# A change to a kernel

A Trainium2 kernel in raw Bass. Each change is traced through the code before it is run; then its result is given, and at the end why.

## The inputs

The reference program's inputs, by name, type and shape:

~~~text
x: float32 [8, 112, 512]
ctx_2048: float32 [8, 375, 512]
L0_xattn_q_w: float32 [512, 512]
L0_xattn_q_b: float32 [512]
L0_xattn_k_w: float32 [512, 512]
L0_xattn_k_b: float32 [512]
L0_xattn_v_w: float32 [512, 512]
L0_xattn_v_b: float32 [512]
L0_xattn_k_img_w: float32 [512, 512]
L0_xattn_k_img_b: float32 [512]
L0_xattn_v_img_w: float32 [512, 512]
L0_xattn_v_img_b: float32 [512]
L0_xattn_o_w: float32 [512, 512]
L0_xattn_o_b: float32 [512]
L0_xattn_norm_q_w: float32 [512]
L0_xattn_norm_k_w: float32 [512]
L0_xattn_norm_k_img_w: float32 [512]
L0_ffn_W1: float32 [8, 512, 1024]
L0_ffn_b1: float32 [8, 1024]
L0_ffn_W2: float32 [8, 1024, 1024]
L0_ffn_b2: float32 [8, 1024]
L0_ffn_W3: float32 [8, 1024, 512]
L0_ffn_b3: float32 [8, 512]
L0_ffn_Wg: float32 [512, 8]
L0_ffn_bg: float32 [8]
~~~

## The kernel

This version passes the check below. Parts that the changes do not touch are left out, as marked.

~~~python
from contextlib import ExitStack
import concourse.bass as bass
from concourse import mybir
F32 = mybir.dt.float32
F32R = mybir.dt.float32r
U32 = mybir.dt.uint32
I32 = mybir.dt.int32
ALU = mybir.AluOpType
ACT = mybir.ActivationFunctionType
AX = mybir.AxisListType
P = 128
B, L, D = 8, 112, 512
NC = D // P
NH, HD = 16, 32
IMG, KEYS = 257, 375
TXT = KEYS - IMG
IMGE = IMG + 1
KT = 3
TAIL = KEYS - 2 * P
KP = KEYS + 1
TOK = L + KEYS
E, H = 8, 1024
T = B * L
BLOCK = 256
MAX_BLOCKS = (2 * T - E) // BLOCK + E
REGION = 9 * P
ROW = 528
FAR = 4096
PIECE = 2048
PIECES = 8
LN_EPS, RMS_EPS = 1e-5, 1e-6
WQ, WKI, WK, WVI, WV, WO = range(6)
V_QB, V_KB, V_KIB, V_VB, V_VIB, V_NQ, V_NK, V_NKI = range(8)
BIG = ("k0", "k1", "kt", "o", "qt", "k2", "k3", "v0", "v1", "v2")
FILL = {0: [("k0", 0, 4)], 1: [("k1", 0, 4)], 2: [("kt", 0, 2)], 3: [("kt", 2, 4)], 4: [("o", 0, 2), ("kx", 0, 1)],
        5: [("o", 2, 3), ("xT", 0, 1), ("o", 3, 4)], 6: [("qt", 0, 2)], 7: [("qt", 2, 4)], 8: [("k2", 0, 4), ("q", 0, 1)], 9: [("k3", 0, 4)],
        10: [("v0", 0, 2)], 11: [("v0", 2, 4), ("ms", 0, 1)], 12: [("v1", 0, 2)], 13: [("rb", 0, 1), ("v1", 2, 4)],
        14: [("v2", 0, 2)], 15: [("v2", 2, 4)]}
# ... lines 39 to 46 stand in the diff
LAG = 2
FIRST, LAST, DONE = 0, B - 1, B
def tile_use(name, b):
# ... lines 50 to 56 stand in the diff
    return g % 2, g // 2
FULL = -(-T // BLOCK)
PARTS = (slice(0, IMGE), slice(IMG, KEYS))
FILLS = BLOCK // P
def cross_attention_moe(nc, x, ctxT, ctx_last, wT, vecs, o_b, wg, bg, experts, b12, b3, out):
    with ExitStack() as ctx:
# ... lines 63 to 66 left out
        def sem(name):
            return ctx.enter_context(nc.semaphore(name))
        slots_d = nc.dram_tensor("slots_d", (E * REGION, ROW), F32).ap()
        rows_out = out.rearrange("b l d -> (b l) d")
        vlast_d = nc.dram_tensor("vlast_d", (B, D), F32).ap()
        w2 = sb("w2", [P, 12 * PIECE], F32R)
        c2 = sb("c2", [P, 2 * NC * (IMGE + TAIL)], F32R)
        scr = sb("scr", [P, 14304])
        kq = sb("kq", [P, 4 * KP + 2 * NC * L], F32R)
        xb, xn, xr, x1 = sb("xb", [P, D]), sb("xn", [P, D]), sb("xr", [P, D]), sb("x1", [P, D])
        rows = sb("rows", [P, 2, ROW])
# ... lines 78 to 84 left out
        obr = sb("obr", [P, D])
        wgs, bgr = sb("wgs", [P, NC, E]), sb("bgr", [P, E])
        b12s = sb("b12s", [P, E, 16])
        pidx, lneps, mhalf = sb("pidx", [P, 1]), sb("lneps", [P, 1]), sb("mhalf", [P, 4])
        st1, mv1, ve1, rs1 = sb("st1", [P, 6]), sb("mv1", [P, 2]), sb("ve1", [P, 1]), sb("rs1", [P, 1])
        st2, mv2, ve2, rs2 = sb("st2", [P, 6]), sb("mv2", [P, 2]), sb("ve2", [P, 1]), sb("rs2", [P, 1])
        msb, rr = sb("msb", [P, 4]), sb("rr", [P, 4])
        nmax, sums = sb("nmax", [P, 2, 4, 2]), sb("sums", [P, 2, 4, 2])
        rsum, af = sb("rsum", [P, 2, 4, 2]), sb("af", [P, L])
# ... lines 94 to 100 stand in the diff
            return scr[:, off[0] - n:off[0]]
        kn, vn = [None, None], [None, None]
# ... lines 103 to 106 left out
        cr = part(NC * KEYS).rearrange("p (c k) -> p c k", c=NC)
# ... lines 108 to 113 left out
        probs_at = off[0]
        probs = part(4 * KT * P).rearrange("p (s k) -> p s k", s=4)
# ... lines 116 to 122 stand in the diff
        halves = c2[:, :].rearrange("p (i n) -> p i n", i=2)
        cH, cL = ((halves[:, i, 0:NC * IMGE].rearrange("p (c k) -> p c k", c=NC),
# ... lines 125 to 144 left out
        before = scr[:, 384:384 + 16 * E].rearrange("p (j e) -> p j e", e=E)
# ... lines 146 to 155 left out
        EH = [w2[:, i * PIECE:(i + 1) * PIECE] for i in range(4)]
        EL = [w2[:, (4 + i) * PIECE:(5 + i) * PIECE] for i in range(4)]
# ... lines 158 to 165 left out
        pvb = psum("pvb", [P, 512])
        hid = [tiles[:, 0, :], tiles[:, 1, :], ptb[:, :], pvb[:, :]]
# ... lines 168 to 174 stand in the diff
            "squares", "xT_mm", "kx_mm", "q_mm", "ms_mm", "rb_mm", "xT_read", "kx_read", "q_read", "ms_read", "rb_read", "sum_a", "sum_b", "r_done", "rms_done", "q_done", "k_done", "qh_done", "ql_done", "kh_done", "kl_done",
            "s_ready", "max_done", "exp_done", "inverted", "normal_img", "normal_txt", "t_ready", "pt_done",
# ... lines 177 to 179 left out
            "share_set", "gathered", "row_done", "added",
            "eh_done", "el_done", "y_piece", "hid_ready", "gel_done", "hh_done", "hl_done",
# ... lines 182 to 188 stand in the diff
        def taken(eng, name, b):
            bank, cnt = tile_use(name, b)
# ... lines 191 to 240 stand in the diff
                    sp.wait_ge(S["k_done"], NC * B)
                    for pc in range(3):
                        sp.dma_start(raw[pc], experts[0, pc]).then_inc(raw_in[pc], 16)
                if has_tail(b):
                    taken(sp, "o", b)
                    sp.dma_start(out[b - 1], x1[0:L, :]).then_inc(S["x1_stored"], 16)
                if has_heads(b):
                    if has_tail(b):
                        sp.wait_ge(S["gate_ready"], b)
                    sp.dma_start(xr[0:L, :], x[b]).then_inc(S["xr_in"], 16)
            bodies(body)
            sp.wait_ge(S["pv_ready"], NC * B)
# ... lines 253 to 278 left out
                    sp.sem_inc(S["held"], 1)
            for slot in range(3):
                sp.wait_ge(raw_in[slot], 16 * 2 * (used + 1))
                sp.sem_inc(S["held"], 1)
            for name, value in (("xs_in", 16 * (used + 1)), ("xT_ready", used + 1), ("el_done", PIECES * used + 3),
                                ("hl_done", 16 * used + 4), ("added", 32 * used)):
                sp.wait_ge(S[name], value)
                sp.sem_inc(S["held"], 1)
            sp.wait_ge(raw_in[3], 16 * 2 * (used + 1))
            sp.sem_inc(S["held"], 1)
            sp.wait_ge(S["b3_in"], 16 * (used + 1))
            sp.sem_inc(S["held"], 1)
        @block.gpsimd
        def _(pool):
            pool.iota(iota[:, :], [[1, P]], base=0, channel_multiplier=0, allow_small_or_imprecise_dtypes=True)
            pool.iota(pidx[:, :], [[1, 1]], base=0, channel_multiplier=1, allow_small_or_imprecise_dtypes=True)
# ... lines 295 to 304 stand in the diff
            pool.tensor_copy(rows[:, 1, D:D + 1].bitcast(U32), far[:, :]).then_inc(S["zeroed"], 1)
            def rstd(b_count, mv, ve, rs, tag):
                pool.wait_ge(S[tag + "_mv"], b_count)
                pool.tensor_tensor(ve[0:L, :], mv[0:L, 1:2], lneps[0:L, :], ALU.add).then_inc(S[tag + "_var"], 1)
                pool.wait_ge(S[tag + "_var"], b_count)
                pool.tensor_tensor(rs[0:L, :], ve[0:L, :], mhalf[0:L, 0:1], ALU.pow).then_inc(S[tag + "_rstd"], 1)
            def square(name, b, p):
                if name in ("q", "kx"):
                    pool.wait_ge(S[name + "_read"], b + 2)
                else:
                    taken(pool, name, b)
                if name == "q":
                    to, of = sq[:, :, 0:L], qn[:, 1 - p, :, :]
                elif name == "kx":
                    to, of = sq[:, :, L + IMG:TOK], kn[1 - p][:, :, IMG:KEYS]
                else:
                    c = int(name[1])
                    to, of = sq[:, c, L:L + IMG], kn[1 - p][:, c, 0:IMG]
                pool.tensor_tensor(to, of, of, ALU.mult).then_inc(S["squares"], 1)
            def split_keys(b, p, c):
                pool.wait_ge(S["k_done"], NC * b + c + 1)
                if not (fixed(b, 0) and c < 2):
                    pool.wait_ge(S["s_ready"], NC * b + c - 1)
                pool.tensor_copy(kH[:, c % 2, :], kn[p][:, c, :]).then_inc(S["kh_done"], 1)
            def split_queries(b, p):
                pool.wait_ge(S["q_done"], b + 1)
                if not fixed(b, 0):
                    pool.wait_ge(S["s_ready"], NC * b)
                pool.tensor_copy(qH, qn[:, p, :, :]).then_inc(S["qh_done"], 1)
# ... lines 334 to 336 left out
            def split_ctx_high(n, i):
                pool.wait_ge(S["c_in"], 16 * (n + 1))
                taken(pool, ("v1", "v2")[i], n - 2)
                pool.tensor_copy(c_part(cH)[i], cr[:, :, PARTS[i]]).then_inc(S[("ch0_done", "ch1_done")[i]], 1)
# ... lines 341 to 357 left out
            def scatter(r):
                pool.wait_ge(S["slotu_done"], r + 1)
                for c in range(2):
# ... lines 361 to 375 stand in the diff
                    if h == 3 and has_tail(b):
                        attended_high(b - 1, 3)
                        if fixed(b, FIRST + 1):
                            pool.wait_ge(S["small_in"], 64)
                        pool.wait_ge(S["xr_in"], 16 * b)
                        pool.tensor_tensor(xr[0:L, :], xr[0:L, :], obr[0:L, :], ALU.add).then_inc(S["xr_ob"], 1)
                    if h == 4 and has_route(b):
                        if fixed(b, FIRST + 2):
                            pool.wait_ge(S["zero_stored"], 16 * E)
# ... lines 385 to 387 left out
                    if h == 7 and has_tail(b):
                        rstd(b, mv2, ve2, rs2, "ln2")
# ... lines 390 to 397 stand in the diff
                        split_queries(b + 1, 1 - p)
# ... lines 399 to 404 stand in the diff
            pool.wait_ge(S["zeroed"], 2)
            pool.tensor_copy(rows[:, 0, D:D + 1].bitcast(U32), far[:, :]).then_inc(S["zeroed"], 1)
            scatter(LAST)
            pool.wait_ge(S["zeroed"], 3)
            pool.wait_ge(S["fill_ready"], 1)
            for t in range(FILLS):
                for e in range(E):
                    pool.indirect_dma_start(
                        out=slots_d, out_offset=bass.IndirectOffsetOnAxis(ap=fillu[:, t, e:e + 1], axis=0),
                        in_=rows[:, 0, :], in_offset=None).then_inc(S["filled"], 16)
            pool.wait_ge(S["x1_stored"], 16 * B)
            pool.wait_ge(S["slots_done"], 1)
            used = pool.value_load(ebi[0:1, MAX_BLOCKS + 1:MAX_BLOCKS + 2], min_val=1, max_val=MAX_BLOCKS)
            for j in range(MAX_BLOCKS):
                if j < E:
                    add_block(j)
                else:
                    with pool.If(used > j):
# ... lines 423 to 438 stand in the diff
                    act.activation(xs2[:, 0, :, :], pvb[:, 0:NC * L].rearrange("p (c q) -> p c q", c=NC),
                                   ACT.Copy).then_inc(S["xh_done"], 1)
                    return
                if name == "rb":
                    act.wait_ge(S["rb_mm"], b + 2)
                    if not fixed(b, -1):
                        act.wait_ge(S["k_done"], NC * (b + 1))
                    act.activation(rms[:, :], pvb[:, 0:TOK], ACT.Copy).then_inc(S["rb_read"], 1)
                    return
                bank, cnt = tile_use(name, b)
                act.wait_ge(tile_ready[bank], cnt + 1)
                if name in ("v0", "v1", "v2"):
                    t = int(name[1])
                    rows = P if t < 2 else TAIL
                    act.activation(vn[1 - p][0:rows, t, :], tiles[0:rows, bank, :], ACT.Copy).then_inc(tile_free[bank], 1)
                if name in ("qt", "kt"):
                    rows = L if name == "qt" else TXT
                    act.activation(xn[0:rows, :], tiles[0:rows, bank, :], ACT.Copy).then_inc(tile_free[bank], 1)
                if name in ("k0", "k1", "k2", "k3"):
                    c = int(name[1])
                    bias = vec[:, V_KIB, c:c + 1]
                    act.activation(kn[1 - p][:, c, 0:IMG], tiles[:, bank, 0:IMG], ACT.Identity, bias=bias).then_inc(tile_free[bank], 1)
# ... lines 461 to 474 left out
            def take_transposed(b, h):
# ... lines 476 to 478 left out
                act.activation(probT[:, h % 8, :, :], ptb[:, 0:KT * L].rearrange("p (t q) -> p t q", t=KT),
                               ACT.Copy).then_inc(S["pt_done"], 1)
            def gate_exp(r):
                act.wait_ge(S["lg_max"], r + 1)
                act.activation(ex[0:L, :], lg[0:L, :], ACT.Exp, bias=lmax[0:L, :], accum_out=gsum[0:L, :]).then_inc(S["g_exp"], 1)
# ... lines 484 to 493 stand in the diff
                        weigh(b, p, h)
# ... lines 495 to 508 left out
                    if h == 12 and has_tail(b):
                        act.wait_ge(S["gate_in"], b)
                        act.activation(xt, pvb[:, 0:NC * L].rearrange("p (c q) -> p c q", c=NC), ACT.Copy).then_inc(S["xt_done"], 1)
# ... lines 512 to 514 left out
                        gate_exp(b - 2)
# ... lines 516 to 525 stand in the diff
                act.wait_ge(S["xT_ready"], j + 1)
                act.activation(xTH, xTb[:, :, :].rearrange("p b (c n) -> p (b c) n", n=BLOCK), ACT.Copy).then_inc(S["xTh_done"], 1)
# ... lines 528 to 531 left out
            act.wait_ge(S["small_in"], 64)
# ... lines 533 to 552 left out
        def _(dve):
# ... lines 554 to 561 stand in the diff
            dve.tensor_scalar(ids[:, :], iota[:, 0:B], float(L), pidx[:, 0:1], ALU.mult, ALU.add)
            dve.tensor_scalar(upper[:, :], iota[:, :], pidx[:, 0:1], None, ALU.is_gt).then_inc(S["nq_done"], 1)
            dve.wait_ge(S["vec_in"], 16)
            dve.tensor_scalar(nq[:, :], vec[:, V_NQ, :], float(HD) ** -0.5, None, ALU.mult).then_inc(S["nq_done"], 1)
            dve.tensor_tensor(vbias[:, :], vec[:, V_VB, :], vec[:, V_VIB, :], ALU.add).then_inc(S["vbias_done"], 1)
            def split_ctx_low(n, i):
                dve.wait_ge(S[("ch0_done", "ch1_done")[i]], n)
                dve.tensor_tensor(c_part(cL)[i], cr[:, :, PARTS[i]], c_part(cH)[i].bitcast(F32), ALU.subtract).then_inc(S["cl_done"], 1)
            def ln_stats(count, src, st, mv, tag):
                dve.bn_stats(st[0:L, :], src[0:L, :]).then_inc(S[tag + "_stats"], 1)
                dve.wait_ge(S[tag + "_stats"], count)
                dve.sem_inc(S["aggr"], 1)
                dve.bn_aggr(mv[0:L, :], st[0:L, :]).then_inc(S[tag + "_mv"], 1)
# ... lines 575 to 592 stand in the diff
                dve.scalar_tensor_tensor(k[:, IMG:KEYS], k[:, IMG:KEYS], vec[:, V_NK, c:c + 1], rms[:, L + IMG:TOK],
                                         ALU.mult, ALU.mult).then_inc(S["k_done"], 1)
            def take_o(b):
# ... lines 596 to 600 left out
                dve.tensor_tensor(x1[0:L, :], tiles[0:L, bank, :], xr[0:L, :], ALU.add).then_inc(tile_free[bank], 1)
            def take_x(b):
                dve.wait_ge(S["xh_done"], b + 2)
                dve.tensor_tensor(xs2[:, 1, :, :], pvb[:, 0:NC * L].rearrange("p (c q) -> p c q", c=NC),
                                  xs2[:, 0, :, :].bitcast(F32), ALU.subtract).then_inc(S["xT_read"], 1)
            def take_q(b, p):
                dve.wait_ge(S["q_mm"], b + 2)
                dve.tensor_tensor(qn[:, 1 - p, :, :], pvb[:, 0:NC * L].rearrange("p (c q) -> p c q", c=NC),
                                  vec[:, V_QB, :].unsqueeze(2).to_broadcast([P, NC, L]), ALU.add).then_inc(S["q_read"], 1)
            def take_kx(b, p):
                dve.wait_ge(S["kx_mm"], b + 2)
                dve.tensor_tensor(kn[1 - p][:, :, IMG:KEYS], pvb[:, 0:NC * TXT].rearrange("p (c k) -> p c k", c=NC),
                                  vec[:, V_KB, :].unsqueeze(2).to_broadcast([P, NC, TXT]), ALU.add).then_inc(S["kx_read"], 1)
            def take_ms(b):
                dve.wait_ge(S["ms_mm"], b + 2)
                dve.tensor_scalar(msb[:, :], pvb[:, 0:4], 1.0 / D, RMS_EPS, ALU.mult, ALU.add).then_inc(S["ms_read"], 1)
            def normalise_queries(b, p):
                dve.wait_ge(S["rb_read"], b + 2)
                for c in range(NC):
                    q = qn[:, 1 - p, c, :]
                    last = dve.scalar_tensor_tensor(q, q, nq[:, c:c + 1], rms[:, 0:L], ALU.mult, ALU.mult)
                last.then_inc(S["q_done"], 1)
            def add_squares(b, i):
                dve.wait_ge(S["squares"], (NC + 2) * (b + 2) - 1 + i)
                dve.tensor_tensor(sq[:, i, :], sq[:, i, :], sq[:, i + 2, :], ALU.add).then_inc(S["sum_a"], 1)
            def add_sums(b):
                dve.wait_ge(S["sum_a"], 2 * (b + 2))
                dve.tensor_tensor(sq[:, 0, :], sq[:, 0, :], sq[:, 1, :], ALU.add).then_inc(S["sum_b"], 1)
            def split_keys_low(b, p, c):
                dve.wait_ge(S["kh_done"], NC * b + c + 1)
                dve.tensor_tensor(kL[:, c % 2, :], kn[p][:, c, :], kH[:, c % 2, :].bitcast(F32), ALU.subtract).then_inc(S["kl_done"], 1)
            def split_queries_low(b, p):
                dve.wait_ge(S["qh_done"], b + 1)
                dve.tensor_tensor(qL, qn[:, p, :, :], qH.bitcast(F32), ALU.subtract).then_inc(S["ql_done"], 1)
# ... lines 635 to 674 left out
            def gate_slots(r):
                dve.wait_ge(S["rank_ready"], r + 1)
                dve.tensor_tensor(pick[0:L], bc(pvb[0:L, 0:E].unsqueeze(1), [L, 2, E]), sel[0:L], ALU.mult).then_inc(S["rank_read"], 1)
# ... lines 678 to 682 left out
            def table_constants():
                number8 = iota[:, 0:E]
                dve.tensor_tensor(notbelow, bc(number8.unsqueeze(2), [P, E, E]), bc(number8.unsqueeze(1), [P, E, E]), ALU.is_ge)
                dve.tensor_scalar(blocks, iota[:, 0:16], float(BLOCK), None, ALU.mult)
                dve.tensor_scalar(places, iota[:, 0:FILLS], float(P), pidx[:, 0:1], ALU.mult, ALU.add)
# ... lines 688 to 700 stand in the diff
                        invert_sums(b, h - 1)
                    if h % 4 == 0 and has_heads(b):
# ... lines 703 to 718 left out
                    if h in KEYS_AT and (has_prep if h > 1 else has_heads)(b):
                        c, step = KEYS_AT[h]
                        normalise_keys(p if step else 1 - p, c)
                    if h == 2 and has_tail(b):
# ... lines 723 to 729 stand in the diff
                        take_x(b)
# ... lines 731 to 764 left out
                    if fixed(b, DONE) and h in (2, 3, 8):
                        convert((2, 3, 8).index(h), (2, 3, 8).index(h))
# ... lines 767 to 772 stand in the diff
            gate_slots(LAST)
# ... lines 774 to 829 left out
        def _(pe):
            def three(out, wh, wl, xh, xl, start, stop):
                pe.matmul(out, wh, xh, start=start, stop=False)
                pe.matmul(out, wh, xl, start=False, stop=False)
                return pe.matmul(out, wl, xh, start=False, stop=stop)
            def stage(name, lo, hi, b, p):
                n = b + 1
# ... lines 837 to 844 stand in the diff
                        if has_heads(b):
# ... lines 846 to 848 left out
                    src, rows = {"xT": (xb, L), "q": (xn, L), "kx": (xn, TXT)}[name]
                    for c in range(NC):
                        mm = pe.transpose(pvb[:, c * rows:(c + 1) * rows], src[0:rows, c * P:(c + 1) * P], ident[0:rows, 0:rows])
                    mm.then_inc(S[name + "_mm"], 1)
                    return
                if name == "ms":
                    pe.wait_ge(S["sum_b"], n + 1)
                    pe.wait_ge(S["q_read"], b + 2)
                    if has_heads(b):
                        pe.wait_ge(S["a_done"], NC * b + 2)
                    for t in range(4):
                        mm = pe.matmul(pvb[:, t:t + 1], ssum[:, t * P:(t + 1) * P], ones[:, 0:1], start=True, stop=True)
                    mm.then_inc(S["ms_mm"], 1)
                    return
                if name == "rb":
# ... lines 864 to 866 left out
                    for t in range(4):
                        mm = pe.transpose(pvb[:, t * P:(t + 1) * P], rr[:, t:t + 1].to_broadcast([P, P]), ident[:, :])
# ... lines 869 to 933 left out
            def attend(b, p, g):
# ... lines 935 to 947 left out
                for t, rows in enumerate((P, P, TAIL)):
                    for i in range(4):
                        h = 4 * g + i
                        mm = pe.matmul(pvb[HD * i:HD * i + HD, 0:L], vn[p][0:rows, t, HD * h:HD * h + HD],
                                       probT[0:rows, h % 8, t, :], start=(t == 0), stop=(t == KT - 1))
                mm.then_inc(S["pv_ready"], 1)
            def rank(r):
                pe.wait_ge(S["g_mask"], r + 1)
                if r:
                    pe.wait_ge(S["g_sofar"], r)
# ... lines 958 to 966 stand in the diff
                    if h < LAG:
# ... lines 968 to 975 left out
                    if h == 12 and has_tail(b):
                        pe.wait_ge(S["xg_done"], b)
                        pe.wait_ge(S["a_done"], NC * b + 2 * has_heads(b))
# ... lines 979 to 982 left out
                        for c in range(NC):
                            mm = pe.transpose(pvb[:, c * L:(c + 1) * L], rows[0:L, 1 - p, c * P:(c + 1) * P], ident[0:L, 0:L])
                        mm.then_inc(S["gate_in"], 1)
                    if h == 15 and has_tail(b):
                        pe.wait_ge(S["xt_done"], b)
                        pe.wait_ge(S["a_done"], NC * b + 3 * has_heads(b))
                        for c in range(NC):
                            mm = pe.matmul(pvb[0:L, 0:E], xt[:, c, :], wgs[:, c, :], start=(c == 0), stop=(c == NC - 1))
                        mm.then_inc(S["gate_ready"], 1)
                    if h == 3 and has_route(b):
                        pe.wait_ge(S["a_done"], NC * b)
# ... lines 994 to 1016 stand in the diff
            pe.wait_ge(S["g_sofar"], B)
            pe.matmul(ptb[:, 0:E], ones[0:L, :], sofar[0:L, :], start=True, stop=True).then_inc(S["count_ready"], 1)
            pe.wait_ge(S["slots_done"], 1)
            def turn(j):
                pe.wait_ge(S["xs_in"], 16 * (j + 1))
                pe.wait_ge(S["xTl_done"], j)
                for c in range(NC):
                    for t in range(2):
                        mm = pe.transpose(xTb[:, c // 2, (c % 2) * BLOCK + t * P:(c % 2) * BLOCK + (t + 1) * P],
                                          xs[:, t, c * P:(c + 1) * P], ident[:, :])
                mm.then_inc(S["xT_ready"], 1)
            turn(0)
            used = pe.value_load(ebi[0:1, MAX_BLOCKS + 1:MAX_BLOCKS + 2], min_val=1, max_val=MAX_BLOCKS)
            with pe.Fori(0, MAX_BLOCKS) as j:
                with pe.If(j < used):
                    pe.wait_ge(S["xTl_done"], j + 1)
                    for pc in range(PIECES):
                        pe.wait_ge(S["el_done"], PIECES * j + pc + 1)
                        slot = pc % 4
                        if pc < 6:
                            width, K, per = (512, NC, 4) if pc < 2 else (256, 8, 2)
                            wh = EH[slot].rearrange("p (c n) -> p c n", n=width)
                            wl = EL[slot].rearrange("p (c n) -> p c n", n=width)
# ... lines 1040 to 1103 left out
~~~

## The check

Each version is built for the chip and then run in the instruction-level simulator with its race detector on. The run must end, and the outputs must be finite and agree with the reference within bounds. A version can fail by a data race, a semaphore race, a deadlock, NaN or inf, wrong values, a read of memory that it has not written, or a refusal by the build. The simulator fills memory that was never written with NaN and refuses most reads of bytes that still belong to an earlier tile. The race detector takes semaphore waits and drains, with what follows from them, as order. Queue order serves between TensorE's matmuls and transposes, except in the row-tile case below; on another engine it does not order a compute instruction's write after an earlier compute instruction's read, whatever the distance. It also counts as data races, when nothing orders them, two engines on one PSUM bank and 32-partition quadrant, reads included; two matmuls from different row tiles of one tiling mode into one bank and quadrant; and two Pool instructions in which different Q7 cores both read or both write the same 16 partitions, the cores being counted from each operand's start partition. A wait on an engine's compute instruction covers its earlier compute instructions. Most reads of SBUF or PSUM bytes last written under another tensor's name are refused, padding included.

## Change 1, to the kernel above

~~~diff
--- before.py
+++ after.py
@@ -39,8 +39,10 @@
 EVACUATE_AT = {1: ["k0"], 2: ["k1"], 4: ["kt"], 5: ["xT"], 8: ["qt"], 9: ["k2"], 12: ["v0"], 13: ["rb"], 14: ["v1"]}
 CHUNKS = [range(0, 4), range(4, 8)] + [range(8 + 2 * i, 10 + 2 * i) for i in range(4)]
 KEYS_AT = {14: (1, 0), 0: (2, -1), 1: (3, -1)}
-ORDER = (WKI, WK, WQ, WVI, WV, WO)
-WEIGHTS_AT = {2: 2, 7: 3, 11: 4, 15: 5}
+ORDER = (WQ, WK, WKI, WVI, WV)
+BIG_FIRST = ("qt", "kt", "k0", "k1", "k2", "k3", "v0", "v1", "v2")
+OUT_HIGH_AT = {1: 0, 2: 1, 8: 2, 9: 3}
+OUT_LOW_AT = {2: 0, 3: 1, 9: 2, 10: 3}
 KEYS_HIGH_AT = {1: 1, 5: 2, 8: 3}
 KEYS_LOW_AT = {2: 1, 6: 2, 10: 3}
 SQUARES_AT = {1: "k0", 2: "k1", 5: "kx", 9: "k2", 10: "k3"}
@@ -50,7 +52,9 @@
     i = BIG.index(name)
     o = BIG.index("o")
     each = len(BIG)
-    if b <= FIRST:
+    if b < FIRST:
+        g = BIG_FIRST.index(name)
+    elif b == FIRST:
         g = (each - 1) * (b - FIRST + 1) + i - (i > o)
     else:
         g = 2 * (each - 1) + each * (min(b, LAST) - 1) + (i if b < LAST else b - LAST)
@@ -94,7 +98,7 @@
         rms = sb("rms", [P, TOK])
         xlT = sb("xlT", [P, NC, B])
         xl2 = sb("xl2", [P, 2, NC, B], F32R)
-        vlast = rows[0:B, 0, 0:D]
+        vlast = xr[0:B, :]
         off = [0]
         def part(n):
             off[0] += n
@@ -116,7 +120,10 @@
         probT = part(8 * KT * L).rearrange("p (s t q) -> p s t q", s=8, t=KT)
         assert off[0] <= 14304
         xt = xr[:, 0:NC * L].rearrange("p (c q) -> p c q", c=NC)
-        raw_w = [scr[:, probs_at + i * PIECE:probs_at + (i + 1) * PIECE] for i in range(2)]
+        raw_w = [scr[:, i:i + PIECE] for i in (probs_at, probs_at + PIECE, 0)]
+        raw_o = [x1[:, :], rows[:, 0, 0:D]]
+        side = lambda ap, k: ap[:, k * PIECE // 2:(k + 1) * PIECE // 2]
+        quarter = lambda ap, c: ap[:, c * D:(c + 1) * D]
         wH = lambda m: w2[:, 2 * m * PIECE:(2 * m + 1) * PIECE]
         wL = lambda m: w2[:, (2 * m + 1) * PIECE:(2 * m + 2) * PIECE]
         wv = lambda m: (wH(m).rearrange("p (c o) -> p c o", c=NC), wL(m).rearrange("p (c o) -> p c o", c=NC))
@@ -168,7 +175,7 @@
         xTb = scores[:, 0:2, :]
         yb = scores[:, 2:4, :]
         S = {n: sem(n) for n in (
-            "vec_in", "small_in", "aggr", "held", "wh_done", "wl_done", "xl_in", "xlh", "xll", "consts", "zeroed", "zero_stored",
+            "vec_in", "oh_done", "ol_done", "small_in", "aggr", "held", "wh_done", "wl_done", "xl_in", "xlh", "xll", "consts", "zeroed", "zero_stored",
             "vbias_done", "nq_done", "vlast_mm", "vlast_sb", "vlast_out",
             "x_in", "c_in", "ch0_done", "ch1_done", "cl_done", "xr_in", "xr_ob", "ln1_stats", "ln1_mv", "ln1_var", "ln1_rstd", "xn_done",
             "ln2_stats", "ln2_mv", "ln2_var", "ln2_rstd", "xh_done",
@@ -182,7 +189,8 @@
             "xs_in", "xT_ready", "xTh_done", "xTl_done", "y_sb")}
         tile_ready = [sem(f"tile_ready{i}") for i in range(2)]
         tile_free = [sem(f"tile_free{i}") for i in range(2)]
-        wraw_in = [sem(f"wraw_in{i}") for i in range(2)]
+        wraw_in = [[sem(f"wraw_in{i}{k}") for k in range(2)] for i in range(3)]
+        out_in = [sem(f"out_in{i}") for i in range(2)]
         raw_in = [sem(f"raw_in{i}") for i in range(4)]
         scattered = [sem(f"scattered{i}") for i in range(2)]
         vrow_in = [sem(f"vrow_in{i}") for i in range(2)]
@@ -191,50 +199,67 @@
             eng.wait_ge(tile_free[bank], cnt + 1)
         block = ctx.enter_context(nc.Block())
         def bodies(body):
-            for b in range(-1, DONE + 1):
+            for b in range(FIRST, DONE + 1):
                 body(b, b % 2)
         fixed = lambda b, v: b == v
         has_prep = lambda b: b < LAST
         has_tail = lambda b: b > FIRST
         has_route = lambda b: b > FIRST + 1
-        has_heads = lambda b: not (fixed(b, -1) or fixed(b, DONE))
+        has_heads = lambda b: FIRST <= b <= LAST
         has = lambda name, b: (has_tail if name == "o" else has_prep)(b)
         c_part = lambda halves: (halves[0], halves[1][:, :, 1:TAIL])
         @block.sync
         def _(sp):
             sp.dma_start(vec[:, :, :], vecs).then_inc(S["vec_in"], 16)
-            for i, m in enumerate(ORDER):
-                if i >= 2:
-                    sp.wait_ge(S["wh_done"], i - 1)
-                    sp.wait_ge(S["wl_done"], i - 1)
-                sp.dma_start(raw_w[i % 2], wT[m]).then_inc(wraw_in[i % 2], 16)
-                if i == 0:
-                    sp.dma_start(cr, ctxT[0]).then_inc(S["c_in"], 16)
-                if i == 1:
-                    sp.dma_start(xb[0:L, :], x[0]).then_inc(S["x_in"], 16)
-                    sp.dma_start(xlT[:, :, :], ctx_last).then_inc(S["xl_in"], 16)
             def next_context(b):
                 sp.wait_ge(S["ch0_done"], b + 2)
                 sp.wait_ge(S["ch1_done"], b + 2)
                 sp.wait_ge(S["cl_done"], 2 * (b + 2))
                 sp.dma_start(cr, ctxT[b + 2]).then_inc(S["c_in"], 16)
+            def next_x(b):
+                sp.wait_ge(S["xh_done"], b + 2)
+                sp.dma_start(xb[0:L, :], x[b + 2]).then_inc(S["x_in"], 16)
+            def load_weights(i):
+                for k in range(2):
+                    if i >= 3:
+                        sp.wait_ge(S["wh_done"], 2 * (i - 3) + k + 1)
+                        sp.wait_ge(S["wl_done"], 2 * (i - 3) + k + 1)
+                    sp.dma_start(side(raw_w[i % 3], k), side(wT[ORDER[i]], k)).then_inc(wraw_in[i % 3][k], 16)
+            def load_out_weight(c):
+                if c > 1:
+                    sp.wait_ge(S["oh_done"], c - 1)
+                    sp.wait_ge(S["ol_done"], c - 1)
+                sp.dma_start(raw_o[c % 2], quarter(wT[WO], c)).then_inc(out_in[c % 2], 16)
+            sp.dma_start(xb[0:L, :], x[0]).then_inc(S["x_in"], 16)
+            load_weights(0)
+            sp.dma_start(cr, ctxT[0]).then_inc(S["c_in"], 16)
+            for i in range(1, 5):
+                load_weights(i)
+                if i == 2:
+                    sp.dma_start(xlT[:, :, :], ctx_last).then_inc(S["xl_in"], 16)
+            next_x(-1)
+            next_context(-1)
+            sp.wait_ge(S["zeroed"], 1)
+            load_out_weight(0)
+            load_out_weight(1)
+            for e in range(E):
+                sp.dma_start(slots_d[e * REGION:e * REGION + BLOCK, :].rearrange("(p r) d -> p r d", p=P),
+                             rows[:, 1, :].unsqueeze(1).to_broadcast([P, FILLS, ROW])).then_inc(S["zero_stored"], 16)
             def body(b, p):
                 if has_heads(b):
+                    if fixed(b, FIRST):
+                        sp.wait_ge(S["vlast_sb"], 1)
+                        sp.dma_start(vlast_d, vlast).then_inc(S["vlast_out"], 16)
+                        sp.wait_ge(S["vlast_out"], 16)
                     taken(sp, "v2", b - 1)
                     sp.dma_start(vn[p][0:1, 2, :], vlast_d[b:b + 1, :]).then_inc(vrow_in[p], 16)
                 if has_prep(b):
                     if b < LAST - 1:
-                        sp.wait_ge(S["xh_done"], b + 2)
-                        sp.dma_start(xb[0:L, :], x[b + 2]).then_inc(S["x_in"], 16)
+                        next_x(b)
                         next_context(b)
-                if fixed(b, -1):
-                    sp.wait_ge(S["zeroed"], 1)
-                    for e in range(E):
-                        sp.dma_start(slots_d[e * REGION:e * REGION + BLOCK, :].rearrange("(p r) d -> p r d", p=P),
-                                     rows[:, 1, :].unsqueeze(1).to_broadcast([P, FILLS, ROW])).then_inc(S["zero_stored"], 16)
-                    sp.wait_ge(S["vlast_sb"], 1)
-                    sp.dma_start(vlast_d, vlast).then_inc(S["vlast_out"], 16)
-                    sp.wait_ge(S["vlast_out"], 16)
+                    if fixed(b, FIRST):
+                        load_out_weight(2)
+                        load_out_weight(3)
                 if fixed(b, LAST):
                     sp.wait_ge(S["pv_ready"], NC * LAST)
                     sp.wait_ge(S["cl_done"], 2 * B)
@@ -295,10 +320,6 @@
             pool.memset(ones[:, :], 1.0)
             pool.memset(mhalf[:, :], -0.5)
             pool.memset(lneps[:, :], LN_EPS).then_inc(S["consts"], 1)
-            pool.dma_start(obr[:, :], o_b.rearrange("(a d) -> a d", a=1).partition_broadcast(P)).then_inc(S["small_in"], 16)
-            pool.dma_start(wgs[:, :, :], wg).then_inc(S["small_in"], 16)
-            pool.dma_start(bgr[:, :], bg.rearrange("(a d) -> a d", a=1).partition_broadcast(P)).then_inc(S["small_in"], 16)
-            pool.dma_start(b12s[:, :, :], b12).then_inc(S["small_in"], 16)
             pool.memset(rows[:, :, :], 0.0)
             pool.memset(far[:, :], float(FAR)).then_inc(S["consts"], 1)
             pool.wait_ge(S["consts"], 2)
@@ -361,15 +382,32 @@
                     pool.indirect_dma_start(
                         out=slots_d, out_offset=bass.IndirectOffsetOnAxis(ap=slotu[0:L, r % 2, c:c + 1], axis=0),
                         in_=rows[0:L, r % 2, :], in_offset=None).then_inc(scattered[r % 2], 16)
+            def rms_power(b):
+                pool.wait_ge(S["ms_read"], b + 2)
+                pool.tensor_tensor(rr[:, :], msb[:, :], mhalf[:, :], ALU.pow).then_inc(S["r_done"], 1)
+            def first():
+                rstd(1, mv1, ve1, rs1, "ln1")
+                pool.wait_ge(S["c_in"], 16)
+                for i in range(2):
+                    pool.tensor_copy(c_part(cH)[i], cr[:, :, PARTS[i]]).then_inc(S[("ch0_done", "ch1_done")[i]], 1)
+                pool.dma_start(obr[:, :], o_b.rearrange("(a d) -> a d", a=1).partition_broadcast(P)).then_inc(S["small_in"], 16)
+                pool.dma_start(wgs[:, :, :], wg).then_inc(S["small_in"], 16)
+                pool.dma_start(bgr[:, :], bg.rearrange("(a d) -> a d", a=1).partition_broadcast(P)).then_inc(S["small_in"], 16)
+                pool.dma_start(b12s[:, :, :], b12).then_inc(S["small_in"], 16)
+                for name in ("q", "k0", "kx", "k1", "k2", "k3"):
+                    square(name, -1, 1)
+                rms_power(-1)
+                rstd(2, mv1, ve1, rs1, "ln1")
+                split_queries(0, 0)
+                split_keys(0, 0, 0)
+                split_ctx_high(1, 0)
             def body(b, p):
-                if fixed(b, -1):
-                    rstd(1, mv1, ve1, rs1, "ln1")
                 for h in range(NH):
-                    if h == 0 and has_prep(b) and not fixed(b, -1):
+                    if h == 0 and has_prep(b):
                         split_ctx_high(b + 1, 1)
                     if h in KEYS_HIGH_AT and has_heads(b):
                         split_keys(b, p, KEYS_HIGH_AT[h])
-                    if h == 1 and has_prep(b) and not fixed(b, -1):
+                    if h == 1 and has_prep(b):
                         pool.wait_ge(S["ms_read"], b + 1)
                     if h in SQUARES_AT and has_prep(b):
                         square(SQUARES_AT[h], b, p)
@@ -390,8 +428,7 @@
                     if h == 9 and has_prep(b):
                         square("q", b, p)
                     if h == 12 and has_prep(b):
-                        pool.wait_ge(S["ms_read"], b + 2)
-                        pool.tensor_tensor(rr[:, :], msb[:, :], mhalf[:, :], ALU.pow).then_inc(S["r_done"], 1)
+                        rms_power(b)
                     if h == 13 and has_prep(b + 1):
                         rstd(b + 3, mv1, ve1, rs1, "ln1")
                     if h == 14 and has_prep(b):
@@ -399,6 +436,7 @@
                         split_keys(b + 1, 1 - p, 0)
                     if h == 14 and has_prep(b + 1):
                         split_ctx_high(b + 2, 0)
+            first()
             bodies(body)
             pool.wait_ge(scattered[0], 32 * (B // 2))
             pool.memset(rows[:, 0, :], 0.0).then_inc(S["zeroed"], 1)
@@ -423,16 +461,12 @@
                         add_block(j)
         @block.scalar
         def _(act):
-            def split_weights(i):
-                act.wait_ge(wraw_in[i % 2], 16 * (i // 2 + 1))
-                act.activation(wH(ORDER[i]), raw_w[i % 2], ACT.Copy).then_inc(S["wh_done"], 1)
-            split_weights(0)
-            act.wait_ge(S["c_in"], 16)
-            for i in range(2):
-                act.activation(c_part(cH)[i], cr[:, :, PARTS[i]], ACT.Copy).then_inc(S[("ch0_done", "ch1_done")[i]], 1)
-            split_weights(1)
-            act.wait_ge(S["xl_in"], 16)
-            act.activation(xl2[:, 0, :, :], xlT[:, :, :], ACT.Copy).then_inc(S["xlh"], 1)
+            def split_weights(i, k):
+                act.wait_ge(wraw_in[i % 3][k], 16 * (i // 3 + 1))
+                act.activation(side(wH(ORDER[i]), k), side(raw_w[i % 3], k), ACT.Copy).then_inc(S["wh_done"], 1)
+            def split_out_weight(c):
+                act.wait_ge(out_in[c % 2], 16 * (c // 2 + 1))
+                act.activation(quarter(wH(WO), c), raw_o[c % 2], ACT.Copy).then_inc(S["oh_done"], 1)
             def evacuate(name, b, p):
                 if name == "xT":
                     act.wait_ge(S["xT_mm"], b + 2)
@@ -484,10 +518,33 @@
             def convert(use, slot):
                 act.wait_ge(raw_in[slot], 16 * (use + 1))
                 act.activation(EH[slot], raw[slot], ACT.Copy).then_inc(S["eh_done"], 1)
+            def first():
+                for k in range(2):
+                    split_weights(0, k)
+                evacuate("xT", -1, 1)
+                for k in range(2):
+                    split_weights(1, k)
+                evacuate("qt", -1, 1)
+                for k in range(2):
+                    split_weights(2, k)
+                evacuate("kt", -1, 1)
+                split_weights(3, 0)
+                evacuate("k0", -1, 1)
+                split_weights(3, 1)
+                evacuate("k1", -1, 1)
+                act.wait_ge(S["xl_in"], 16)
+                act.activation(xl2[:, 0, :, :], xlT[:, :, :], ACT.Copy).then_inc(S["xlh"], 1)
+                evacuate("k2", -1, 1)
+                split_weights(4, 0)
+                evacuate("k3", -1, 1)
+                split_weights(4, 1)
+                evacuate("v0", -1, 1)
+                evacuate("rb", -1, 1)
+                evacuate("v1", -1, 1)
             def body(b, p):
                 for h in range(NH):
-                    if fixed(b, -1) and h in WEIGHTS_AT:
-                        split_weights(WEIGHTS_AT[h])
+                    if fixed(b, FIRST) and h in OUT_HIGH_AT:
+                        split_out_weight(OUT_HIGH_AT[h])
                     if h == 10 and has_prep(b):
                         evacuate("k3", b, p)
                     if h % 4 and has_heads(b):
@@ -516,10 +573,11 @@
                     if fixed(b, DONE) and h == 3:
                         for pc in range(3):
                             convert(0, pc)
-                    if fixed(b, -1) and h == 15:
+                    if fixed(b, FIRST) and h == 1:
                         act.wait_ge(S["vlast_mm"], 1)
                         act.activation(vlast, pvb[0:B, :], ACT.Copy).then_inc(S["vlast_sb"], 1)
                         act.wait_ge(S["vbias_done"], 1)
+            first()
             bodies(body)
             gate_exp(LAST)
             def split_input(j):
@@ -554,8 +612,7 @@
             dve.wait_ge(S["consts"], 1)
             for half in (cH, cL):
                 dve.memset(half[1][:, :, 0:1].bitcast(F32), 0.0)
-            for i in range(2):
-                dve.memset(kn[i][:, :, KEYS:KP], 0.0)
+            dve.memset(kn[0][:, :, KEYS:KP], 0.0)
             dve.tensor_scalar(ident[:, :], iota[:, :], pidx[:, 0:1], None, ALU.is_equal).then_inc(S["nq_done"], 1)
             dve.wait_ge(S["nq_done"], 1)
             dve.tensor_scalar(sofar[:, :], iota[:, 0:E], float(REGION), ident[:, 0:1], ALU.mult, ALU.mult)
@@ -575,18 +632,13 @@
             def ln_apply(count, dst, src, mv, rs, tag, done):
                 dve.wait_ge(S[tag + "_rstd"], count)
                 dve.tensor_scalar(dst, src[0:L, :], mv[0:L, 0:1], rs[0:L, 0:1], ALU.subtract, ALU.mult).then_inc(S[done], 1)
-            def split_weights(i):
-                dve.wait_ge(S["wh_done"], i + 1)
-                dve.tensor_tensor(wL(ORDER[i]), raw_w[i % 2], wH(ORDER[i]).bitcast(F32), ALU.subtract).then_inc(S["wl_done"], 1)
-            split_weights(0)
-            split_ctx_low(1, 0)
-            split_ctx_low(1, 1)
-            dve.wait_ge(S["x_in"], 16)
-            ln_stats(1, xb, st1, mv1, "ln1")
-            ln_apply(1, xb[0:L, :], xb, mv1, rs1, "ln1", "xn_done")
-            split_weights(1)
-            dve.wait_ge(S["xlh"], 1)
-            dve.tensor_tensor(xl2[:, 1, :, :], xlT[:, :, :], xl2[:, 0, :, :].bitcast(F32), ALU.subtract).then_inc(S["xll"], 1)
+            def split_weights(i, k):
+                dve.wait_ge(S["wh_done"], 2 * i + k + 1)
+                dve.tensor_tensor(side(wL(ORDER[i]), k), side(raw_w[i % 3], k), side(wH(ORDER[i]), k).bitcast(F32),
+                                  ALU.subtract).then_inc(S["wl_done"], 1)
+            def split_out_weight(c):
+                dve.wait_ge(S["oh_done"], c + 1)
+                dve.tensor_tensor(quarter(wL(WO), c), raw_o[c % 2], quarter(wH(WO), c).bitcast(F32), ALU.subtract).then_inc(S["ol_done"], 1)
             def normalise_keys(p, c):
                 k = kn[p][:, c, :]
                 dve.scalar_tensor_tensor(k[:, 0:IMG], k[:, 0:IMG], vec[:, V_NKI, c:c + 1], rms[:, L:L + IMG], ALU.mult, ALU.mult)
@@ -688,13 +740,46 @@
                 for k in range(FULL):
                     last = dve.tensor_scalar(steps_at[:, :, k], number8, float(REGION), float(k * BLOCK), ALU.mult, ALU.add)
                 last.then_inc(S["table"], 1)
+            def first():
+                dve.wait_ge(S["x_in"], 16)
+                ln_stats(1, xb, st1, mv1, "ln1")
+                split_weights(0, 0)
+                ln_apply(1, xb[0:L, :], xb, mv1, rs1, "ln1", "xn_done")
+                split_weights(0, 1)
+                take_x(-1)
+                for i in range(2):
+                    split_ctx_low(1, i)
+                for i in range(1, 3):
+                    for k in range(2):
+                        split_weights(i, k)
+                take_q(-1, 1)
+                split_weights(3, 0)
+                take_kx(-1, 1)
+                split_weights(3, 1)
+                dve.wait_ge(S["xlh"], 1)
+                dve.tensor_tensor(xl2[:, 1, :, :], xlT[:, :, :], xl2[:, 0, :, :].bitcast(F32), ALU.subtract).then_inc(S["xll"], 1)
+                for k in range(2):
+                    split_weights(4, k)
+                for i in range(2):
+                    add_squares(-1, i)
+                add_sums(-1)
+                take_ms(-1)
+                dve.wait_ge(S["wl_done"], 10)
+                dve.memset(kn[1][:, :, KEYS:KP], 0.0)
+                dve.memset(probs[:, :, KEYS:KT * P], 0.0)
+                dve.wait_ge(S["x_in"], 32)
+                ln_stats(2, xb, st1, mv1, "ln1")
+                normalise_queries(-1, 1)
+                normalise_keys(0, 0)
+                split_queries_low(0, 0)
+                split_keys_low(0, 0, 0)
+                normalise_keys(0, 1)
+                ln_apply(2, xb[0:L, :], xb, mv1, rs1, "ln1", "xn_done")
+                split_ctx_low(2, 0)
             def body(b, p):
                 for h in range(NH):
-                    if fixed(b, -1) and h in WEIGHTS_AT:
-                        split_weights(WEIGHTS_AT[h])
-                    if fixed(b, -1) and h == 15:
-                        dve.wait_ge(S["wl_done"], 6)
-                        dve.memset(probs[:, :, KEYS:KT * P], 0.0)
+                    if fixed(b, FIRST) and h in OUT_LOW_AT:
+                        split_out_weight(OUT_LOW_AT[h])
                     if h == 0 and has_tail(b):
                         invert_sums(b - 1, NH - 1)
                     if h and has_heads(b):
@@ -723,7 +808,7 @@
                         attended(b - 1, 3)
                     if h == 3 and has_tail(b):
                         attended_low(b - 1, 3)
-                    if h == 1 and has_prep(b) and not fixed(b, -1):
+                    if h == 1 and has_prep(b):
                         split_ctx_low(b + 2, 1)
                     if h == 5 and has_prep(b):
                         take_kx(b, p)
@@ -767,6 +852,7 @@
                     if h == 0 and fixed(b, FIRST):
                         dve.wait_ge(S["small_in"], 64)
                         dve.wait_ge(S["zero_stored"], 16 * E)
+            first()
             bodies(body)
             gate_weights(LAST)
             gate_choice(LAST)
@@ -837,8 +923,13 @@
                 if name in ("xT", "kx", "q"):
                     if name == "xT":
                         pe.wait_ge(S["xn_done"], n + 1)
-                        pe.wait_ge(S["kx_read"], b + 2)
+                        if not fixed(b, -1):
+                            pe.wait_ge(S["kx_read"], b + 2)
                     else:
+                        if name == "kx" and fixed(b, -1):
+                            pe.wait_ge(S["q_read"], 1)
+                        if name == "kx" and fixed(b, FIRST):
+                            pe.wait_ge(S["vlast_sb"], 1)
                         if name == "kx" and has_route(b):
                             pe.wait_ge(S["rank_read"], b - 1)
                         taken(pe, "qt" if name == "q" else "kt", b)
@@ -958,9 +1049,6 @@
                 pe.matmul(pvb[0:L, 0:E], upper[0:L, 0:L], msk[0:L, :], start=True, stop=False)
                 pe.matmul(pvb[0:L, 0:E], ones[0:L, 0:L], sofar[0:L, :], start=False, stop=True).then_inc(S["rank_ready"], 1)
             def body(b, p):
-                if fixed(b, -1):
-                    pe.wait_ge(S["nq_done"], 3)
-                    pe.wait_ge(S["wl_done"], 1)
                 for h in range(NH):
                     if h % 4 == 0 and has_heads(b):
                         score(b, p, h // 4)
@@ -994,23 +1082,44 @@
                         rank(b - 2)
                     for name, lo, hi in FILL[h]:
                         if has(name, b):
-                            if fixed(b, -1) and lo == 0 and name in ("kt", "qt", "v0", "v2"):
-                                pe.wait_ge(S["wl_done"], 2 + ("kt", "qt", "v0", "v2").index(name))
                             stage(name, lo, hi, b, p)
                     if h == 0 and fixed(b, FIRST):
                         pe.wait_ge(S["small_in"], 64)
-                    if h == 5 and fixed(b, FIRST):
-                        pe.wait_ge(S["wl_done"], 6)
-                if fixed(b, -1):
-                    pe.wait_ge(S["xll"], 1)
-                    pe.wait_ge(S["rb_read"], 1)
-                    wh, wl = wv(WVI)
-                    for c in range(NC):
-                        pe.matmul(pvb[0:B, :], xl2[:, 0, c, :], wh[:, c, :], start=(c == 0), stop=False)
-                        pe.matmul(pvb[0:B, :], xl2[:, 0, c, :], wl[:, c, :], start=False, stop=False)
-                        mm = pe.matmul(pvb[0:B, :], xl2[:, 1, c, :], wh[:, c, :], start=False, stop=(c == NC - 1))
-                    mm.then_inc(S["vlast_mm"], 1)
-                    pe.wait_ge(S["vlast_sb"], 1)
+                    if h == 0 and fixed(b, FIRST):
+                        values_of_last_image_keys()
+                    if h == 15 and fixed(b, FIRST):
+                        pe.wait_ge(S["ol_done"], NC)
+            def values_of_last_image_keys():
+                pe.wait_ge(S["xll"], 1)
+                pe.wait_ge(S["rb_read"], 1)
+                wh, wl = wv(WVI)
+                for c in range(NC):
+                    pe.matmul(pvb[0:B, :], xl2[:, 0, c, :], wh[:, c, :], start=(c == 0), stop=False)
+                    pe.matmul(pvb[0:B, :], xl2[:, 0, c, :], wl[:, c, :], start=False, stop=False)
+                    mm = pe.matmul(pvb[0:B, :], xl2[:, 1, c, :], wh[:, c, :], start=False, stop=(c == NC - 1))
+                mm.then_inc(S["vlast_mm"], 1)
+            def first():
+                pe.wait_ge(S["nq_done"], 3)
+                stage("xT", 0, 1, -1, 1)
+                pe.wait_ge(S["wl_done"], 2)
+                stage("qt", 0, NC, -1, 1)
+                pe.wait_ge(S["wl_done"], 4)
+                stage("kt", 0, 2, -1, 1)
+                stage("q", 0, 1, -1, 1)
+                stage("kt", 2, NC, -1, 1)
+                pe.wait_ge(S["wl_done"], 6)
+                stage("k0", 0, NC, -1, 1)
+                stage("kx", 0, 1, -1, 1)
+                for name in ("k1", "k2", "k3"):
+                    stage(name, 0, NC, -1, 1)
+                pe.wait_ge(S["wl_done"], 8)
+                stage("v0", 0, NC, -1, 1)
+                stage("ms", 0, 1, -1, 1)
+                stage("v1", 0, NC, -1, 1)
+                stage("rb", 0, 1, -1, 1)
+                pe.wait_ge(S["wl_done"], 10)
+                stage("v2", 0, NC, -1, 1)
+            first()
             bodies(body)
             pe.wait_ge(S["lg_done"], B)
             rank(LAST)
~~~

### Trace

1. Hunks in order.
- Constants: `ORDER` drops WO and starts with WQ; `BIG_FIRST`, `OUT_HIGH_AT` and `OUT_LOW_AT` are new. `tile_use` gets a separate order for b=-1.
- `vlast` moves from `rows` to `xr[0:B]`. `raw_w` gets a third slot at `scr[0:2048]`. `raw_o` borrows `x1` and `rows[:,0,0:D]`.
- Semaphores: `oh_done`, `ol_done`, `out_in[2]`, and `wraw_in` as 3x2.
- SP: new load order; `body(-1)` is gone.
- Pool: `first()`; context high copies move here from ACT, and the small loads move later.
- ACT, DVE and PE: a `first()` each. The vlast matmul moves to body 0, h=0. The `kn[1]` pad memset moves after `wl_done` 10.

2. Tile banks. For b=-1, g is qt 0, kt 1, k0 2, k1 3, k2 4, k3 5, v0 6, v1 7, v2 8. PE `first()` opens them in exactly that order; "q", "kx", "ms" and "rb" use `pvb`. For b=0, g=9+i-(i>o), so k0 is 9 (bank 1) and k1 is 10 (bank 0). Nine plus zero continues from 8, so the counts stay dense.

3. Weight slots. `load_weights(3)` refills slot 0 after `wh_done` and `wl_done` reach 1 (k=0) and 2 (k=1). `load_weights(4)` waits 3 and 4. The halves complete in the order (0,0),(0,1),(1,0), and so on, on both engines. ACT waits `wraw_in[0][0]` for 32 at i=3. Each half has its own semaphore, one DMA in flight on it, so 16-counts cannot mix.

4. Could `first()` deadlock?
- DVE computes ln1 and splits WQ; PE runs xT after `xn_done` 1. ACT evacuates xT after both WQ halves, then `take_x` follows.
- PE runs qt at `wl_done` 2. ACT splits weight 1 and then takes qt. DVE splits 1 and 2; weight 2 needs only ACT past qt.
- PE runs kt(0,2) at `wl_done` 4, then q, which waits for qt's bank to be freed. ACT takes kt, `take_q` runs, and k0 starts at `wl_done` 6.
- kx waits `q_read` 1. DVE's `split_weights(3,0)` before `take_kx` needs ACT past kt only.
- ACT's k1 needs PE past kx, which needs DVE past `take_q`. v0 needs `wl_done` 8, reached from ACT's split after k0.
- ms needs `sum_b`. DVE reaches it after `split_weights(4,1)`, which ACT does after k3. rb follows Pool's power; ACT takes rb, then v1.
No cycle appears.

5. Does kt now run before its context is ready, since k0 used to come first? DVE issues both `split_ctx_low(1, i)` before weight 1, and PE waits `wl_done` 4 before kt. A wait on a compute instruction covers its engine's earlier compute instructions, and each low half itself waited for Pool's high half. Closed.

6. `xn` is written by qt and then kt. ACT's kt evacuation waits for kt's tile, finished by PE's `kt(2, NC)`, issued after q's transposes. The Trainium skill's TensorE page says matmuls start and complete in program order, so q has read `xn`. `pvb`: kx waits `q_read`; ms waits `sum_b`, which follows `kx_read` through the squares; rb comes after `ms_read` through `r_done`.

7. Squares: Pool's order is q, k0, kx, k1, k2, k3. `add_squares(-1,0)` waits for 5, which includes q, kx and k2; i=1 waits for 6. The chunk additions therefore have their inputs. In body 0, `ms_read` 1 protects `sq` before reuse.

8. LN: `ln_stats(2)` overwrites `st1`, `mv1` and Pool's `ve1`. It waits `x_in` 32, whose load waits `xh_done` 1, after xT read the normalised `xb`. `ln_apply(1)` waited on Pool's rstd 1, so `bn_aggr` had finished. Ordered without relying on the queue.

9. `raw_w[2]` covers scr 0..2047, loaded once, with WKI. Does it strike `kn[0]`, whose pad DVE clears early? The layout lines 103 to 106 are left out, so this cannot be settled. `kn, vn = [None, None], [None, None]` is filled by index, which fits an order with buffer 1 first, and the diff defers exactly the `kn[1]` pad to `wl_done` 10. If buffer 1 is first, its first new writer after that pad is k0 of b=0, behind PE's `wl_done` 6. This remains a risk, not a finding.

10. `probs` pads are cleared after `wl_done` 10, so slots 0 and 1 have been read. The first exp follows scores, which need `kl_done` from DVE after that memset.

11. Borrowed `x1` and `rows[:,0]`. SP waits `zeroed` 1, which follows the memset of `rows` through `consts` 2. The zero DMA reads `rows[:,1]` only. Quarters 2 and 3 wait for oh/ol 1 and 2. ACT takes them at h=8 and 9, while SP needs `xh_done` 2 (h=5), `ch1_done` 2 and `cl_done` 4 (DVE h=1): reachable. PE waits `ol_done` 4 at h=15, before "o" of b=1; `take_o` needs that tile, so `x1`, and then `rows` through LN2, are rewritten after every read. At the end `rows[:,0]` is memset before the fill, so weight remnants in partitions 112 to 127 are not filled out.

12. `vlast` in `xr`. ACT writes it at body 0, h=1. SP waits `vlast_sb`, stores, waits `vlast_out` 16, and only afterwards loads `x[0]` into `xr`. PE's matmul waits `rb_read` 1 and `xll`; kx of b=0 waits `vlast_sb` before reusing `pvb`. xT then waits `kx_read` 2. The attend lines are partly left out; `LAG` puts the first group after the h=4 kx.

13. v2 of b=-1 is evacuated by none of the printed ACT lines, neither in `first()` nor in `EVACUATE_AT`. SP's `taken(sp, "v2", b - 1)` and Pool's h=0 `split_ctx_high(b + 1, 1)` use it from the next body, which fits an unseen evacuation early in body 0 for b-1. Nothing printed contradicts that.

14. Handover to body 0. `first()` supplies `q_done` 1, `k_done` 1 and 2, `qh_done` 1, `kh_done` 1, `ql_done` 1, `kl_done` 1, `xn_done` 2, ctx high 0 and ctx low 0. Body 0 continues with keys 2 and 3 at h=0 and 1, ctx half 1, and rstd(3) at h=13. DVE's waits for `small_in` 64 and `zero_stored` 128 depend on nothing in its own body.

15. Operands: Pool's context copies stay in SBUF, and it never touches PSUM, which the Trainium skill's PSUM page forbids. ACT and DVE write the weights' F32R halves as before, in contiguous slices.

16. No printed line yields a fault. The riskiest new access is the output weight in `x1`/`rows`, closed by `pe.wait_ge(S["ol_done"], NC)`. The unseen `kn` layout and v2's evacuation are the remaining doubt. The forecast is a pass.

Verdict before the run: it passes the check (chance of passing: 75 in 100).

### Result

The version passed the check.

## Why change 1 passed

A near version failed with a data race:

~~~text
RaceCondition: Single-core race (core 0)
WRITE(xn) without proper synchronization with prior op READ(xn) which is PE instruction #29, but this WRITE is only synchronized with PE instructions through #28.
Prior Instruction I-4937 :  PE Matmult wait:S[xT_read]>=1 out=[dt.float32@pvb_set:[[512, 128], [1, 112]]] in=[dt.float32@ident_set:[[128, 112], [1, 112]], dt.float32@xn_set:[[512, 112], [1, 128]]] start_tensor_calc=True stop_tensor_calc=True is_transpose=True tile_size=(128, 128) tile_position=(0, 0) 
[cut]
~~~

From that version to this one:

~~~diff
--- before.py
+++ after.py
@@ -1105,6 +1105,7 @@
                 stage("qt", 0, NC, -1, 1)
                 pe.wait_ge(S["wl_done"], 4)
-                stage("kt", 0, NC, -1, 1)
+                stage("kt", 0, 2, -1, 1)
                 stage("q", 0, 1, -1, 1)
+                stage("kt", 2, NC, -1, 1)
                 pe.wait_ge(S["wl_done"], 6)
                 stage("k0", 0, NC, -1, 1)
~~~

The easiest place to break is `xn`, which ACT writes twice in its `first()`: `evacuate("qt", -1, 1)`, then `evacuate("kt", -1, 1)`. Between them PE's "q" transposes read it. ACT's second write waits only for `tile_ready` of kt's tile, so that signal must come after q's reads.

It does: PE issues `stage("kt", 0, 2, -1, 1)`, then `stage("q", 0, 1, -1, 1)`, then `stage("kt", 2, NC, -1, 1)`. The matmul that completes kt's tile follows q's transposes. The TensorE page of the Trainium skill says that matmuls start and complete in program order; the check's text says a wait on an engine's compute instruction covers its earlier compute instructions.

The near version had `stage("kt", 0, NC, -1, 1)` before "q". Its message names a PE transpose reading `xn` into `pvb` with 112 columns and a wait on `xT_read`, which is a q transpose, and says the write is synchronized only through instruction #28, one short of #29. The writer is not printed; it is likely ACT's kt evacuation. In the kernel before the change, "q" stands at `h` 8 and the next kt is staged at `h` 2 and 3 of the following body, so its signal already came later.

The trace in hindsight. The forecast was right. Step 6 decided it: it names both writes of `xn`, q's read between them, and kt's second half issued after q, which is the order the near version lacked. One detail of step 8 is false: `ln_stats(2, ...)` writes only `st1` and `mv1`, and it is Pool's `rstd(2, ...)` that overwrites `ve1`; the order that the step concludes still holds, since Pool waits for `ln1_mv` 2. Step 9 (the layout of `kn` and `scr`), step 13 (the evacuation of v2), the waits of rb in step 6, the scores' wait in step 10, and the place of the first attend group in step 12 rested on left-out lines. The pass settles in the simulator that none of these doubts breaks the check; a run on the chip is not run.

To carry over. When a prologue reorders work so that one staging buffer is written twice with PE reads between, check that the semaphore the second write waits for leads back, directly or through another engine's wait, to the last of those reads, or to a PE matmul, transpose or drain issued after them.
